# A change to a kernel

A Trainium2 kernel in raw Bass. Each change is traced through the code before it is run; then its result is given, and at the end why.

## The inputs

From the reference program:

~~~python
kernel_name = 'mk_adj_resnorm_d1_adj_r2_537992'
_drawn_inputs = setup_inputs
def setup_inputs(seed: int=0):
    np.random.seed(seed)
    _w = jnp.asarray
    def _rec_inputs():
        import jax
        import jax.numpy as jnp
        _gk = jax.random.key(seed)
        x = -0.0002422 + 1 * jax.random.normal(jax.random.fold_in(_gk, 1), (128, 128, 512), jnp.float32)
        _a = jax.random.bernoulli(jax.random.fold_in(_gk, 2), 0.125, (128, 128, 128))
        adj = _a.astype(jnp.int32)
        return (x, adj)
    x, adj = _rec_inputs()
    def _L0_gnn_setup():
        import jax, jax.numpy as jnp
        import numpy as np
        IN_DIM = 512
        OUT_DIM = 512
        BATCH = 128
        NUM_OBJS = 100
        key = jax.random.key(seed)
        k1, k2, k3, k4, k5 = jax.random.split(key, 5)
        stdv = 1.0 / np.sqrt(OUT_DIM)
        feature = jax.random.normal(k1, (BATCH, NUM_OBJS, IN_DIM), dtype=jnp.float32)
        graph = jax.random.randint(k2, (BATCH, NUM_OBJS, NUM_OBJS), 0, 2, dtype=jnp.int32)
        weight = jax.random.uniform(k3, (IN_DIM, OUT_DIM), dtype=jnp.float32, minval=-stdv, maxval=stdv)
        wq = jax.random.uniform(k4, (IN_DIM, OUT_DIM), dtype=jnp.float32, minval=-stdv, maxval=stdv)
        wk = jax.random.uniform(k5, (IN_DIM, OUT_DIM), dtype=jnp.float32, minval=-stdv, maxval=stdv)
        return {'feature': feature, 'graph': graph, 'weight': weight, 'wq': wq, 'wk': wk}
    _L0_gnn_all = _L0_gnn_setup()
    _L0_gnn_in = {k: v for k, v in _L0_gnn_all.items() if k in ('weight', 'wq', 'wk')}
    del _L0_gnn_all
    return {'x': x, 'adj': adj, 'L0_gnn_weight': _L0_gnn_in['weight'], 'L0_gnn_wq': _L0_gnn_in['wq'], 'L0_gnn_wk': _L0_gnn_in['wk']}
def setup_inputs(seed=0):
    import zlib
    import numpy as np
    out = dict(_drawn_inputs(seed))
    spreads = {}
    factors = {}
    for name, (base, spread) in spreads.items():
        noise = np.random.default_rng([zlib.crc32(name.encode()), seed]).standard_normal(out[name].shape)
        drawn = base * np.exp(spread * noise) if base else spread * noise
        out[name] = jnp.asarray(drawn.astype(out[name].dtype))
    for name, factor in factors.items():
        out[name] = (out[name] * factor).astype(out[name].dtype)
    return out
~~~

## The kernel

This version passes the check below. Parts that the changes do not touch are left out, as marked.

~~~python
from contextlib import ExitStack
import concourse.bass as bass
from concourse import mybir
F32 = mybir.dt.float32
F32R = mybir.dt.float32r
BF16 = mybir.dt.bfloat16
I32 = mybir.dt.int32
ALU = mybir.AluOpType
ACT = mybir.ActivationFunctionType
AX_X = mybir.AxisListType.X
P = 128
BANK = 512
HALF = 256
EPS = 1e-5
WARM_UP = 16
A11, A12, A22, S1, S2, S3, S4 = range(7)
PRODUCTS = (A11, S2, S1, S3, A12, A22, S4)
NTH = {k: n + 1 for n, k in enumerate(PRODUCTS)}
EACH = len(PRODUCTS)
FIRST = 2
A21 = S4
WHOLE = 8
def graph_attention_layernorm(nc, xt, x, adjt, w, wqt, wkt, out):
    pairs = xt.shape[0]
    nodes, d = x.shape[1], x.shape[2]
    chunks = d // P
    assert nodes == P and d == BANK and chunks == 4 and pairs % 4 == 0 and pairs >= 12
    rounds = pairs // 4
    x_q = x.rearrange("(q b) n d -> q n b d", b=2)
    out_q = out.rearrange("(q b) n d -> q n b d", b=2)
    ctx = ExitStack()
    with ctx:
        def sb(name, shape, dt=F32, to=ctx):
            return to.enter_context(nc.sbuf_tensor(name, shape, dt))
        def sem(name):
            return ctx.enter_context(nc.semaphore(name))
# ... lines 37 to 39 left out
        xo_hi0, xo_lo0 = sb("xo_hi0", [P, 7, 2, HALF], F32R), sb("xo_lo0", [P, 7, 2, HALF], F32R)
# ... lines 41 to 43 left out
        minus_half = sb("minus_half", [P, 2])
        ignored = sb("ignored", [P, 2])
        neg_max, row_sum, row_inv = sb("neg_max", [P, 2]), sb("row_sum", [P, 2]), sb("row_inv", [P, 2])
        x_sum = [sb(f"x_sum{s}", [P, 2]) for s in range(2)]
        neg_mean = [sb(f"neg_mean{s}", [P, 2]) for s in range(2)]
        square_sum = [sb(f"square_sum{s}", [P, 2]) for s in range(2)]
        var_eps = [sb(f"var_eps{s}", [P, 2]) for s in range(2)]
        rstd = [sb(f"rstd{s}", [P, 2]) for s in range(2)]
        offset = [sb(f"offset{s}", [P, 2]) for s in range(2)]
# ... lines 53 to 62 left out
        v_hi = [sb(f"v_hi{s}", [P, 2 * d], F32R) for s in range(2)]
        v_lo = [sb(f"v_lo{s}", [P, 2 * d], F32R) for s in range(2)]
        x_in = [sb(f"x_in{s}", [P, 2, d]) for s in range(2)]
        vt = [sb(f"vt{s}", [P, 3, HALF]) for s in range(2)]
        squares = sb("squares", [P, 2, d])
        x_in += [sb(f"x_in{s}", [P, 2, d]) for s in range(2, 4)]
        adj_in = [sb(f"adj_in{s}", [P, 2, nodes], I32) for s in range(2)]
        kept = [sb(f"kept{s}", [P, 2, nodes]) for s in range(2)]
        alpha_part = sb("alpha_part", [P, nodes])
        masked = sb("masked", [P, 2, nodes])
        expd = sb("expd", [P, 2, nodes])
        p_hi, p_lo = sb("p_hi", [P, 2, nodes], F32R), sb("p_lo", [P, 2, nodes], F32R)
        banks = ctx.enter_context(nc.psum_tensor("banks", [P, 8, BANK], F32))
        bank = [banks[:, i, :] for i in range(8)]
        v_a, v_b, v_c, y_a, y_b, y_c = bank[0:6]
        attended = bank[6:8]
        m_at = (0, 6)
        m_bank = [bank[m_at[i // 2] + i % 2] for i in range(chunks)]
        first_banks = (y_a, y_b), (v_c, y_c)
        def each_chunk(t, blocks):
            return t[:, blocks, :, :].rearrange("p k c n -> p c k n")
        def block_of(t, h, g):
            return t[:, 2 * h - 2:2 * h, (g - 1) * HALF:g * HALF]
        def m_block(h, g):
            return banks[:, m_at[h - 1]:m_at[h - 1] + 2, (g - 1) * HALF:g * HALF]
        def v_cols(t, s):
            return t[:, P:P + HALF] if s == 0 else t[:, 0:HALF]
        def alpha_cols(t, s):
            return t[:, 0:P] if s == 0 else t[:, HALF:HALF + P]
        def raw_of(r, k):
            if isinstance(r, int) and r * 4 + k in (2, 3):
                return early_raw[k % 2]
            return raw[k % 2]
        def each_pair(t):
            return t.rearrange("p (a b) -> p a b" if len(t.shape) == 2 else "p n (a b) -> p n a b", b=P)
        def both_slots(t):
            return each_pair(t)[:, ::3, :] if len(t.shape) == 2 else each_pair(t)[:, :, ::3, :]
# ... lines 100 to 103 left out
        x_loaded = [sem(f"x_loaded{s}") for s in range(4)]
        stored = [sem(f"stored{s}") for s in range(4)]
        m_done, y_done, v_done, attn_done = sem("m_done"), sem("y_done"), sem("v_done"), sem("attn_done")
# ... lines 107 to 114 left out
        wt_done, w_hi_done, wt_hi_done = sem("wt_done"), sem("w_hi_done"), sem("wt_hi_done")
        w_split, wt_split = sem("w_split"), sem("wt_split")
        x_hi_done = [sem(f"x_hi_done{s}") for s in range(2)]
        y_s1, y_c11_hi, y_c11_copied, y_hi_done = sem("y_s1"), sem("y_c11_hi"), sem("y_c11_copied"), sem("y_hi_done")
        v_s1, v_c11_hi, v_rest_hi, alpha_copied = sem("v_s1"), sem("v_c11_hi"), sem("v_rest_hi"), sem("alpha_copied")
        exp_done, p_hi_done, squared, normalised = sem("exp_done"), sem("p_hi_done"), sem("squared"), sem("normalised")
        x_lo_a = [sem(f"x_lo_a{s}") for s in range(2)]
        y_u2, y_u3, y_c22, y_c21, y_c12, y_c11_lo = (
            sem("y_u2"), sem("y_u3"), sem("y_c22"), sem("y_c21"), sem("y_c12"), sem("y_c11_lo"))
        v_u2, v_u3, v_c22, v_c21, v_c12, v_c11_lo, v_rest_lo = (
            sem("v_u2"), sem("v_u3"), sem("v_c22"), sem("v_c21"), sem("v_c12"), sem("v_c11_lo"), sem("v_rest_lo"))
        y_d_second, y_dc21_lo = sem("y_d_second"), sem("y_dc21_lo")
        alpha_added, masked_done, max_done, inv_done, p_lo_done = (
            sem("alpha_added"), sem("masked_done"), sem("max_done"), sem("inv_done"), sem("p_lo_done"))
        residual_done, mean_done, var_done = sem("residual_done"), sem("mean_done"), sem("var_done")
        x_sums = [sem(f"x_sums{s}") for s in range(2)]
        x_lo_s = [sem(f"x_lo_s{s}") for s in range(2)]
        y_d_first, y_lo_done = sem("y_d_first"), sem("y_lo_done")
        kept_done, rstd_done, offset_done = sem("kept_done"), sem("rstd_done"), sem("offset_done")
        M_NTH = {A11: 1, A12: 3, S4: 4, S1: 5, S2: 6, S3: 7, A22: 8}
        M_B12 = 2
        M_PARTS, W_PARTS, WT_PARTS = 8, 3, 3
        def there(r, k):
            return not isinstance(r, int) or 0 <= 4 * r + k < pairs
        def seven(r, k):
            return there(r, k) and (not isinstance(r, int) or 4 * r + k >= FIRST)
        block = ctx.enter_context(nc.Block())
        @block.sync
        def _(sp):
            def load_raw(r, k):
                sp.dma_start(raw_of(r, k)[:, 0:4, :], xt[r * 4 + k, :, :, :]).then_inc(raw_loaded[k % 2], 16)
            def next_raw(r, k):
                sp.wait_ge(x_lo_a[k % 2], (r * 2 + k // 2 - 1) * 2)
                sp.wait_ge(x_lo_s[k % 2], (r * 2 + k // 2 - 1) * 2)
                load_raw(r, k)
            def half(r, k):
                q = r * 4 + k
                if there(r, k + 2):
                    if there(r, k):
                        sp.wait_ge(kept_done, q + 1)
                    sp.dma_start(adj_in[k % 2][:, :, :], adjt[q + 2, :, :, :]).then_inc(adj_loaded[k % 2], 16)
                if k % 2 == 0 and seven(r, k) and there(r, k + 5):
                    next_raw(r, k + 5)
                if there(r, k - 2):
                    sp.wait_ge(normalised, q - 1)
                    s = (k - 2) % 4
                    sp.dma_start(out_q[q - 2, :, :, :], x_in[s][:, :, :]).then_inc(stored[s], 16)
                if there(r, k + 1):
                    s = (k + 1) % 4
                    if there(r, k - 3):
                        sp.wait_ge(stored[s], (r + (k + 1) // 4) * 16)
                    elif q == 1:
                        sp.wait_ge(w_split, W_PARTS)
                        sp.wait_ge(wt_split, WT_PARTS)
                    sp.dma_start(x_in[s][:, :, :], x_q[q + 1, :, :, :]).then_inc(x_loaded[s], 16)
                if k % 2 == 0 and there(r, k) and there(r, k + 6):
                    next_raw(r, k + 6)
            for o in range(chunks):
                sp.dma_start(wqt_raw[:, o, :], wqt[:, o, :]).then_inc(wqk_loaded[o], 16)
                if o >= 2:
                    sp.dma_start(wkt_raw[:, o, :], wkt[:, o, :]).then_inc(wqk_loaded[o], 16)
            for k in range(2):
                load_raw(0, k)
            sp.dma_start(w_raw[:, :, :], w).then_inc(w_loaded, 16)
            sp.wait_ge(wqk_split, 2 * chunks)
            for k in range(2, 4):
                sp.wait_ge(raw_loaded[k % 2], 16)
                load_raw(0, k)
            for k in range(4, 6):
                sp.wait_ge(first_x_lo[k % 2], 3)
                sp.wait_ge(raw_loaded[k % 2], 32)
                load_raw(0, k)
            sp.wait_ge(wt_split, 1)
            half(-1, 2)
            sp.wait_ge(m_split, M_PARTS)
            sp.wait_ge(x_lo_a[1], 2)
            sp.wait_ge(x_lo_s[1], 2)
            half(-1, 3)
            for k in range(4):
                half(0, k)
            with sp.Fori(1, rounds - 2) as r:
                for k in range(4):
                    half(r, k)
            for k in range(4):
                half(rounds - 2, k)
            for k in range(4):
                half(rounds - 1, k)
            half(rounds, 0)
            for b in range(2):
                sp.wait_ge(normalised, pairs + b)
                sp.dma_start(out_q[pairs - 1, :, b, :], x_in[3][:, b, :]).then_inc(stored[3], 16)
            for s in range(4):
                sp.wait_ge(stored[s], rounds * 16 + (16 if s == 3 else 0))
        @block.tensor
        def _(pe):
            def product(to, left, right, opens):
                (l_hi, l_lo), (r_hi, r_lo) = left, right
                for c in range(2):
                    for n, (lt, rt) in enumerate([(l_hi, r_hi), (l_hi, r_lo), (l_lo, r_hi)]):
                        last = nc.tensor.matmul(to, lt[:, c, :], rt[:, c, :], start=opens and c == n == 0,
                                                stop=c == 1 and n == 2, skip_group_check=not opens)
                return last
            def y_product(k, j, s, to, opens=False):
                cols = slice(j * P, (j + 1) * P)
                return product(to[:, 0:HALF], (m_hi[:, k, :, cols], m_lo[:, k, :, cols]),
                               (xo_hi[s][:, k, :, :], xo_lo[s][:, k, :, :]), opens).then_inc(y_done, 1)
            def v_product(k, slot, s, to, opens=False):
                nodes_of = slice(slot * P, (slot + 1) * P)
                left = xo_hi[s][:, k, :, nodes_of], xo_lo[s][:, k, :, nodes_of]
                if k in (A11, A12, A22, S1):
                    cols = slice(slot * P, slot * P + HALF + P)
                    to, right = to[:, 0:HALF + P], (wy_hi[:, k, :, cols], wy_lo[:, k, :, cols])
                else:
                    to, right = v_cols(to, slot), (wr_hi[:, k - S2, :, :], wr_lo[:, k - S2, :, :])
                return product(to, left, right, opens).then_inc(v_done, 1)
            def whole_y(k, j, right, to, opens=False):
                cols = slice(j * P, (j + 1) * P)
                blocks = slice(A11, A21 + 1, A21 - A11) if right == 0 else slice(A12, A22 + 1)
                return product(to.rearrange("p (a b) -> p a b", a=2), (m_hi[:, k, :, cols], m_lo[:, k, :, cols]),
                               (each_chunk(xo_hi[0], blocks), each_chunk(xo_lo[0], blocks)), opens
                               ).then_inc(first_y_done, 1)
            def whole_v(k, beside, slot, to, alpha, opens=False):
                nodes_of = slice(slot * P, (slot + 1) * P)
                left = xo_hi[0][:, k, :, nodes_of], xo_lo[0][:, k, :, nodes_of]
# ... lines 239 to 241 left out
            def first_step(j):
                one, other = first_banks[j]
                if j == 0:
                    for pp in range(2):
                        pe.wait_ge(first_x_lo[pp], 2)
                    pe.wait_ge(m_split, M_NTH[A11])
                whole_y(A11, j, 0, one, opens=True)
                if j == 0:
# ... lines 250 to 313 left out
            def half(r, k):
# ... lines 315 to 369 left out
                if has_v:
                    pe.wait_ge(v_s1, n + 1)
                    pe.wait_ge(y_lo_done, group * 3 + 3)
                    v_product(A12, slot, s, v_a)
                if has_y:
# ... lines 375 to 391 left out
                if has_y:
# ... lines 393 to 395 left out
                    y_product(S4, j, s_next, y_c)
            def attend(r, k):
                q = r * 4 + k
                s = k % 2
                pe.wait_ge(p_lo_done, q + 1)
                if seven(r, k):
                    pe.wait_ge(v_c11_lo, q - FIRST + 1)
                    pe.wait_ge(v_rest_lo, q - FIRST + 1)
                else:
                    pe.wait_ge(first_v_lo, 3 * (q + 1))
                if there(r, k - 1):
                    pe.wait_ge(residual_done, q * 2)
                for b in range(2):
                    cols = slice(b * d, (b + 1) * d)
                    terms = [(p_hi, v_hi[s]), (p_hi, v_lo[s]), (p_lo, v_hi[s])]
                    for n, (p, v) in enumerate(terms):
                        last = nc.tensor.matmul(attended[b], p[:, b, :], v[:, cols], start=n == 0, stop=n == 2)
                    last.then_inc(attn_done, 1)
            pe.wait_ge(zeros_set, 1)
            for _ in range(WARM_UP):
                nc.tensor.matmul(bank[2], zeros[:, 0:P], zeros[:, :], start=True, stop=True)
            def m_products(o, i):
                c = slice(i * P, (i + 1) * P)
                for n, (a, b) in enumerate([(wq_hi, wk_hi), (wq_hi, wk_lo), (wq_lo, wk_hi)]):
                    last = nc.tensor.matmul(m_bank[i], a[:, o, c], b[:, o, :], start=o == n == 0,
                                            stop=o == chunks - 1 and n == 2)
                return last
            for o in range(2):
                pe.wait_ge(wqk_split, 2 * (o + 1))
                for i in range(chunks):
                    m_products(o, i)
            for i in range(chunks):
                for o in range(2, chunks):
                    if i == 0:
                        pe.wait_ge(wqk_split, 2 * (o + 1))
                    last = m_products(o, i)
                last.then_inc(m_done, 1)
            for j in range(2):
                first_step(j)
            for k in range(2):
                first_half(k)
            for k in range(2, 4):
                half(0, k)
            with pe.Fori(1, rounds - 2) as r:
                for k in range(4):
                    half(r, k)
            for k in range(4):
                half(rounds - 2, k)
            for k in range(4):
                half(rounds - 1, k)
            attend(rounds, -1)
        @block.scalar
        def _(act):
            def free_of(r, k, whole, nth):
                q = r * 4 + k
                if seven(r, k - 4):
                    act.wait_ge(v_done, (q - 4 - FIRST) * EACH + NTH[nth])
                elif there(r, k - 4) and whole:
                    act.wait_ge(first_v_done, (q - 4) * WHOLE + whole)
            def x_hi_a11(r, k):
                s, pp = k // 2 % 2, k % 2
                act.wait_ge(raw_loaded[pp], (r * 2 + k // 2 + 1) * 16)
                free_of(r, k, 3, A11)
                nc.scalar.copy(xo_hi[s][:, A11, :, pp * P:(pp + 1) * P],
                               raw_of(r, k)[:, 1, :].rearrange("p (c n) -> p c n", c=2)).then_inc(x_hi_done[pp], 1)
            def x_hi_s123(r, k):
# ... lines 462 to 477 left out
            def y_s1_copy(r, k):
                m, j = r * 4 + k - FIRST, k % 2
                act.wait_ge(y_done, m * EACH + NTH[A11])
                if seven(r, k - 2):
                    before = r * 2 + k // 2 - 2
                    act.wait_ge(y_lo_done, before * 3 + 2 + j)
                    if j == 1:
                        act.wait_ge(y_dc21_lo, before + 1)
                nc.scalar.copy(yt[j][:, 3, :], y_a[:, 0:HALF]).then_inc(y_s1, 1)
            def y_c11(r, k):
                m, j = r * 4 + k - FIRST, k % 2
# ... lines 489 to 521 left out
            def v_rest(r, k):
                n, s = r * 4 + k - FIRST, k % 2
                act.wait_ge(v_c12, n + 1)
                nc.scalar.copy(v_hi[s][:, HALF:2 * d], vt[s][:, :, :].rearrange("p k n -> p (k n)")).then_inc(v_rest_hi, 1)
# ... lines 526 to 531 left out
            def exponent(r, k):
                q = r * 4 + k
                act.wait_ge(max_done, q + 1)
                if there(r, k - 1):
                    act.wait_ge(p_lo_done, q)
                for b in range(2):
                    last = nc.scalar.activation(expd[:, b, :], masked[:, b, :], ACT.Exp, bias=neg_max[:, b:b + 1],
                                                accum_out=row_sum[:, b:b + 1])
                last.then_inc(exp_done, 1)
# ... lines 541 to 548 left out
            def square(r, k):
                q, s, t = r * 4 + k, k % 4, k % 2
                act.wait_ge(residual_done, q * 2 + 2)
                if there(r, k - 2):
                    act.wait_ge(offset_done, q - 1)
                nc.scalar.activation(neg_mean[t][:, :], x_sum[t][:, :], ACT.Copy, scale=-1.0 / d).then_inc(mean_done, 1)
                act.wait_ge(mean_done, q + 1)
                for b in range(2):
                    last = nc.scalar.activation(squares[:, b, :], x_in[s][:, b, :], ACT.Square, bias=neg_mean[t][:, b:b + 1],
                                                accum_out=square_sum[t][:, b:b + 1])
                last.then_inc(squared, 1)
# ... lines 560 to 566 left out
            def half(r, k):
                j = k % 2
                if seven(r, k - 1) and there(r, k):
                    v_rest(r, k - 1)
                if there(r, k):
                    v_s1_copy(r, k)
                if j == 0 and there(r, k):
                    y_hi_c12(r, k + 1)
                if there(r, k + 2):
                    y_s1_copy(r, k + 2)
                if there(r, k + 4):
                    x_hi_a11(r, k + 4)
                if there(r, k - 1):
                    exponent(r, k - 1)
                    if not there(r, k):
                        v_rest(r, k - 1)
                if there(r, k):
                    copy_alpha(r, k)
                if there(r, k - 1):
                    p_high(r, k - 1)
                if j == 1 and there(r, k + 1):
                    y_hi_first_slot(r, k + 1)
                if there(r, k - 2):
                    square(r, k - 2)
                if there(r, k + 4):
                    x_hi_s123(r, k + 4)
                if there(r, k):
                    v_c11(r, k)
                if there(r, k + 2):
                    y_c11(r, k + 2)
                if there(r, k - 2):
                    normalise(r, k - 2)
                if there(r, k + 4):
                    x_hi_a2(r, k + 4)
                if j == 1 and there(r, k + 1):
                    y_hi_second_slot(r, k + 1)
                if j == 1 and there(r, k + 2):
                    y_hi_d_c21(r, k + 2)
                if there(r, k + 4):
                    x_hi_s4(r, k + 4)
# ... lines 607 to 677 left out
            act.wait_ge(wt_done, 4)
            nc.scalar.copy(wr_hi[:, 0:2, :, :], wt[:, 2:4, :, :]).then_inc(wt_hi_done, 1)
            x_hi_a11(0, 4)
            x_hi_s123(0, 4)
            first_v_c22(0)
            y_c11(0, 2)
            nc.scalar.copy(wr_hi[:, S4 - S2, :, :], block_of(w_raw, 2, 2)).then_inc(w_hi_done, 1)
            first_v_c11(0)
            first_v_c12_c21(0)
# ... lines 687 to 698 left out
            act.wait_ge(first_v_done, WHOLE + 6)
            w_t_hi(A22)
            first_v_c11(1)
            y_hi_second_slot(0, 2)
            first_v_c12_c21(1)
            x_hi_a2(0, 5)
            y_hi_d_c21(0, 3)
            x_hi_s4(0, 5)
            for k in range(2, 4):
                half(0, k)
            with act.Fori(1, rounds - 2) as r:
                for k in range(4):
                    half(r, k)
            for k in range(4):
                half(rounds - 2, k)
            for k in range(4):
                half(rounds - 1, k)
            half(rounds, 0)
            for b in range(2):
                one = slice(b, b + 1)
                act.wait_ge(residual_done, pairs * 2 - 1 + b)
                act.wait_ge(offset_done, pairs - 2)
                nc.scalar.activation(neg_mean[1][:, one], x_sum[1][:, one], ACT.Copy, scale=-1.0 / d).then_inc(mean_done, 1)
                act.wait_ge(mean_done, pairs + b)
                nc.scalar.activation(squares[:, b, :], x_in[3][:, b, :], ACT.Square, bias=neg_mean[1][:, one],
                                     accum_out=square_sum[1][:, one]).then_inc(squared, 1)
            for b in range(2):
                one = slice(b, b + 1)
                act.wait_ge(offset_done, pairs + b)
                nc.scalar.activation(x_in[3][:, b, :], x_in[3][:, b, :], ACT.Identity, bias=offset[1][:, one],
                                     scale=rstd[1][:, one]).then_inc(normalised, 1)
        @block.vector
        def _(dve):
            def low(lo, whole, hi):
                return nc.vector.tensor_tensor(lo, whole, hi.bitcast(F32), ALU.subtract)
            def add(to, one, other):
                return nc.vector.tensor_tensor(to, one, other, ALU.add)
            def x_lo_part(r, k, k0, k1, nth, done):
                s, pp = k // 2 % 2, k % 2
                n = slice(pp * P, (pp + 1) * P)
                dve.wait_ge(x_hi_done[pp], (r * 2 + k // 2 - 1) * 4 + nth)
                low(xo_lo[s][:, k0:k1, :, n], raw_of(r, k)[:, k0 + 1:k1 + 1, :].rearrange("p k (c n) -> p k c n", c=2),
                    xo_hi[s][:, k0:k1, :, n]).then_inc(done[pp], 1)
            def y_u2_add(r, k):
                m, j = r * 4 + k - FIRST, k % 2
                dve.wait_ge(y_s1, m + 1)
                dve.wait_ge(y_done, m * EACH + NTH[S2])
                add(yt[j][:, 1, :], y_b[:, 0:HALF], yt[j][:, 3, :]).then_inc(y_u2, 1)
            def y_u3_c22(r, k):
                m, j = r * 4 + k - FIRST, k % 2
                dve.wait_ge(y_done, m * EACH + NTH[S3])
                add(yt[j][:, 2, :], y_b[:, 0:HALF], yt[j][:, 3, :]).then_inc(y_u3, 1)
                dve.wait_ge(y_u3, m + 1)
                add(yt[j][:, 2, :], y_c[:, 0:HALF], yt[j][:, 2, :]).then_inc(y_c22, 1)
            def y_c11_low(r, k):
                j = k % 2
                dve.wait_ge(y_c11_hi, r * 4 + k - FIRST + 1)
                if j == 0:
                    dve.wait_ge(y_c11_copied, r * 2 + k // 2)
                    low(wy_lo[:, 0, 0, 0:P], y_a[:, 0:P], wy_hi[:, 0, 0, 0:P]).then_inc(y_c11_lo, 1)
                else:
                    low(both_slots(wy_lo[:, 0, 1, :]), each_pair(y_a[:, 0:HALF]), both_slots(wy_hi[:, 0, 1, :])
                        ).then_inc(y_c11_lo, 1)
            def y_c21_add(r, k):
                m, j = r * 4 + k - FIRST, k % 2
                dve.wait_ge(y_done, m * EACH + NTH[A22])
                add(yt[j][:, 3, :], y_b[:, 0:HALF], yt[j][:, 3, :]).then_inc(y_c21, 1)
            def y_diff(r, k):
                dve.wait_ge(y_c21, r * 4 + k - FIRST + 1)
                nc.vector.tensor_tensor(yt[1][:, 2, :], yt[1][:, 2, :], yt[1][:, 3, :], ALU.subtract).then_inc(y_d_second, 1)
            def y_lo_d_c21(r, k):
                dve.wait_ge(y_hi_done, (r * 2 + k // 2 - 1) * 4 + 3)
# ... lines 771 to 798 left out
            def keep(b, alpha, t):
                return nc.vector.scalar_tensor_tensor(out=masked[:, b, :], in0=alpha, scalar=0.0, in1=kept[t][:, b, :],
                                                      op0=ALU.max, op1=ALU.mult)
            def mask_first(r, k):
                q, s = r * 4 + k, k % 2
                dve.wait_ge(v_c11_hi, q - FIRST + 1)
                dve.wait_ge(kept_done, q + 1)
                if there(r, k - 1):
                    dve.wait_ge(exp_done, q)
                keep(0, alpha_cols(v_a, s), s)
# ... lines 809 to 817 left out
            def row_max(r, k):
                q = r * 4 + k
                dve.wait_ge(masked_done, q + 1)
                nc.vector.tensor_reduce(neg_max[:, :], masked[:, :, :], AX_X, ALU.max, negate=True).then_inc(max_done, 1)
            def v_rest_low(r, k):
                q, s = r * 4 + k, k % 2
                dve.wait_ge(v_rest_hi, q - FIRST + 1)
                low(v_lo[s][:, HALF:2 * d], vt[s][:, :, :].rearrange("p k n -> p (k n)"), v_hi[s][:, HALF:2 * d]
                    ).then_inc(v_rest_lo, 1)
            def divide(r, k):
                q = r * 4 + k
                dve.wait_ge(exp_done, q + 1)
                nc.vector.reciprocal(row_inv[:, :], row_sum[:, :]).then_inc(inv_done, 1)
            def p_low(r, k):
                q = r * 4 + k
                dve.wait_ge(p_hi_done, q + 1)
                for b in range(2):
                    last = nc.vector.scalar_tensor_tensor(out=p_lo[:, b, :], in0=expd[:, b, :], scalar=row_inv[:, b:b + 1],
                                                          in1=p_hi[:, b, :].bitcast(F32), op0=ALU.mult, op1=ALU.subtract)
                last.then_inc(p_lo_done, 1)
# ... lines 838 to 847 left out
            def variance(r, k):
                q, t = r * 4 + k, k % 2
                dve.wait_ge(squared, q + 1)
                nc.vector.tensor_scalar(var_eps[t][:, :], square_sum[t][:, :], 1.0 / d, EPS, ALU.mult, ALU.add
                                        ).then_inc(var_done, 1)
# ... lines 853 to 980 left out
            dve.wait_ge(w_hi_done, 3)
            low(wr_lo[:, S4 - S2, :, :], block_of(w_raw, 2, 2), wr_hi[:, S4 - S2, :, :]).then_inc(w_split, 1)
            first_v_c12_c21(0)
            row_max(0, 0)
# ... lines 985 to 992 left out
            y_c11_low(0, 3)
            residual(0, 0)
            y_c21_add(0, 3)
            y_diff(0, 3)
            first_v_c11(1)
            first_v_c12_c21(1)
            y_lo_d_c21(0, 3)
            x_lo_part(0, 5, A12, S1, 3, x_lo_a)
            for k in range(2, 4):
                half(0, k)
            with dve.Fori(1, rounds - 2) as r:
                for k in range(4):
                    half(r, k)
            for k in range(4):
                half(rounds - 2, k)
            for k in range(4):
                half(rounds - 1, k)
            half(rounds, 0)
            for b in range(2):
                dve.wait_ge(squared, pairs + b)
                nc.vector.tensor_scalar(var_eps[1][:, b:b + 1], square_sum[1][:, b:b + 1], 1.0 / d, EPS, ALU.mult, ALU.add
                                        ).then_inc(var_done, 1)
        @block.gpsimd
        def _(pool):
            def low(lo, whole, hi):
                return nc.gpsimd.tensor_tensor(lo, whole, hi.bitcast(F32), ALU.subtract)
            def s1_s3(r, k):
                pp, t = k % 2, raw_of(r, k)
                pool.wait_ge(raw_loaded[pp], (r * 2 + k // 2 + 1) * 16)
                nc.gpsimd.tensor_tensor(t[:, 4, :], t[:, 0, :], t[:, 3, :], ALU.add).then_inc(x_sums[pp], 1)
                nc.gpsimd.tensor_tensor(t[:, 6, :], t[:, 1, :], t[:, 0, :], ALU.subtract).then_inc(x_sums[pp], 1)
            def s2_s4(r, k):
                pp, t = k % 2, raw_of(r, k)
                pool.wait_ge(x_sums[pp], (r * 2 + k // 2 - 1) * 4 + 1)
                nc.gpsimd.tensor_tensor(t[:, 5, :], t[:, 4, :], t[:, 1, :], ALU.subtract).then_inc(x_sums[pp], 1)
                pool.wait_ge(x_sums[pp], (r * 2 + k // 2 - 1) * 4 + 3)
                nc.gpsimd.tensor_tensor(t[:, 7, :], t[:, 2, :], t[:, 5, :], ALU.subtract).then_inc(x_sums[pp], 1)
            def x_lo_part(r, k, k0, k1, nth):
                s, pp = k // 2 % 2, k % 2
                n = slice(pp * P, (pp + 1) * P)
                pool.wait_ge(x_hi_done[pp], (r * 2 + k // 2 - 1) * 4 + nth)
                low(xo_lo[s][:, k0:k1, :, n], raw[pp][:, k0 + 1:k1 + 1, :].rearrange("p k (c n) -> p k c n", c=2),
                    xo_hi[s][:, k0:k1, :, n]).then_inc(x_lo_s[pp], 1)
            def y_diff(r, k):
                pool.wait_ge(y_c21, r * 4 + k - FIRST + 1)
                nc.gpsimd.tensor_tensor(yt[0][:, 2, :], yt[0][:, 2, :], yt[0][:, 3, :], ALU.subtract).then_inc(y_d_first, 1)
            def y_lo_first_slot(r, k):
                pool.wait_ge(y_hi_done, (r * 4 + k - FIRST) * 2 + 1)
                low(wy_lo[:, 1:4, 0, 0:P], yt[0][:, 1:4, 0:P], wy_hi[:, 1:4, 0, 0:P]).then_inc(y_lo_done, 1)
            def y_lo_second_slot(r, k):
                pool.wait_ge(y_hi_done, (r * 4 + k - FIRST) * 2 + 2)
                low(wy_lo[:, 0:4, 0, 3 * P:BANK], yt[0][:, 0:4, P:HALF], wy_hi[:, 0:4, 0, 3 * P:BANK]
                    ).then_inc(y_lo_done, 1)
            def y_lo_c12(r, k):
                pool.wait_ge(y_hi_done, (r * 4 + k - FIRST - 1) * 2 + 4)
                low(both_slots(wy_lo[:, 1, 1, :]), each_pair(yt[1][:, 1, :]), both_slots(wy_hi[:, 1, 1, :])
                    ).then_inc(y_lo_done, 1)
            def edges_here(r, k):
                q, s = r * 4 + k, k % 2
                pool.wait_ge(adj_loaded[s], (r * 2 + k // 2 + 1) * 16)
                if there(r, k - 2):
                    pool.wait_ge(masked_done, q - 1)
            def keep(r, k):
                s = k % 2
                nc.gpsimd.tensor_scalar(kept[s][:, :, :], adj_in[s][:, :, :], 0.0, 0.0, ALU.is_equal, ALU.is_equal
                                        ).then_inc(kept_done, 1)
            def root(r, k):
                q, t = r * 4 + k, k % 2
                pool.wait_ge(var_done, q + 1)
                if there(r, k - 2):
                    pool.wait_ge(normalised, q - 1)
                nc.gpsimd.tensor_tensor(rstd[t][:, :], var_eps[t][:, :], minus_half[:, :], ALU.pow).then_inc(rstd_done, 1)
                pool.wait_ge(rstd_done, q + 1)
                nc.gpsimd.tensor_tensor(offset[t][:, :], neg_mean[t][:, :], rstd[t][:, :], ALU.mult).then_inc(offset_done, 1)
            def half(r, k):
                j = k % 2
                if there(r, k):
                    edges_here(r, k)
                if j == 1 and there(r, k + 1):
                    y_diff(r, k + 1)
                if j == 0 and seven(r, k):
                    y_lo_c12(r, k + 1)
                if there(r, k):
                    keep(r, k)
                if j == 0 and there(r, k - 1) and there(r, k + 3):
                    x_lo_part(r, k + 3, S4, S4 + 1, 4)
                if j == 1 and there(r, k + 1):
                    y_lo_first_slot(r, k + 1)
                if there(r, k - 2):
                    root(r, k - 2)
                if there(r, k + 4):
                    x_lo_part(r, k + 4, S1, S4, 2)
                if there(r, k + 5):
                    s1_s3(r, k + 5)
                if j == 1 and there(r, k + 1):
                    y_lo_second_slot(r, k + 1)
                if there(r, k + 5):
                    s2_s4(r, k + 5)
                if j == 0 and there(r, k + 4):
                    x_lo_part(r, k + 4, S4, S4 + 1, 4)
            nc.gpsimd.memset(minus_half[:, :], -0.5).then_inc(half_set, 1)
            nc.gpsimd.memset(zeros[:, :], 0.0).then_inc(zeros_set, 1)
            for k in range(2, 4):
                s1_s3(0, k)
                s2_s4(0, k)
            pool.wait_ge(w_loaded, 16)
            nc.gpsimd.tensor_tensor(wt[:, 1, :, :], block_of(w_raw, 1, 2), block_of(w_raw, 1, 1), ALU.subtract
                                    ).then_inc(wt_done, 1)
            nc.gpsimd.tensor_tensor(wt[:, 3, :, :], block_of(w_raw, 2, 2), block_of(w_raw, 1, 2), ALU.subtract
                                    ).then_inc(wt_done, 1)
            pool.wait_ge(wt_done, 1)
            nc.gpsimd.tensor_tensor(wt[:, 2, :, :], block_of(w_raw, 2, 2), wt[:, 1, :, :], ALU.subtract
                                    ).then_inc(wt_done, 1)
            pool.wait_ge(wt_done, 3)
            nc.gpsimd.tensor_tensor(wt[:, 0, :, :], block_of(w_raw, 2, 1), wt[:, 2, :, :], ALU.subtract
                                    ).then_inc(wt_done, 1)
            s1_s3(0, 4)
            s2_s4(0, 4)
            pool.wait_ge(half_set, 1)
            pool.wait_ge(wt_hi_done, 1)
            low(wr_lo[:, 0:2, :, :], wt[:, 2:4, :, :], wr_hi[:, 0:2, :, :]).then_inc(wt_split, 1)
            half(0, 0)
            cols = slice(P, P + HALF)
            for k, nth in ((S1, 2), (A22, 3)):
                if k == A22:
                    half(0, 1)
                pool.wait_ge(wt_hi_done, nth)
                low(wy_lo[:, k, :, cols], wt[:, k - A22, :, :], wy_hi[:, k, :, cols]).then_inc(wt_split, 1)
            for k in range(2, 4):
                half(0, k)
            with pool.Fori(1, rounds - 2) as r:
                for k in range(4):
                    half(r, k)
            for k in range(4):
                half(rounds - 2, k)
            for k in range(4):
                half(rounds - 1, k)
            half(rounds, 0)
            for b in range(2):
                one = slice(b, b + 1)
                pool.wait_ge(var_done, pairs + b)
                pool.wait_ge(normalised, pairs - 2)
                nc.gpsimd.tensor_tensor(rstd[1][:, one], var_eps[1][:, one], minus_half[:, one], ALU.pow).then_inc(rstd_done, 1)
                pool.wait_ge(rstd_done, pairs + b)
                nc.gpsimd.tensor_tensor(offset[1][:, one], neg_mean[1][:, one], rstd[1][:, one], ALU.mult
                                        ).then_inc(offset_done, 1)
def kernel(x, adj, L0_gnn_weight, L0_gnn_wq, L0_gnn_wk):
    import numpy as np
    import concourse.bacc as bacc
    from concourse.bass_utils import run_bass_kernel_spmd
    x, adj = np.asarray(x), np.asarray(adj)
    batch, nodes, d = x.shape
    pairs, chunks = batch // 2, d // P
    def rows_in_chunks(m):
        m = np.asarray(m)
        return np.ascontiguousarray(m.reshape(chunks, P, m.shape[1]).transpose(1, 0, 2))
    halves = x.reshape(pairs, 2, nodes, 2, 2, P).transpose(0, 5, 1, 3, 4, 2)
    quarters = np.stack([halves[:, :, 1, 0], halves[:, :, 0, 0], halves[:, :, 0, 1], halves[:, :, 1, 1]], axis=2)
    arrays = {
        "xt": np.ascontiguousarray(quarters).reshape(pairs, P, 4, 2 * nodes),
        "x": np.ascontiguousarray(x),
# ... lines 1154 to 1159 left out
    args = {k: nc.dram_tensor(f"in_{k}", a.shape, mybir.dt.from_np(a.dtype), kind="ExternalInput").ap()
            for k, a in arrays.items()}
    out = nc.dram_tensor("out_y", x.shape, F32, kind="ExternalOutput").ap()
# ... lines 1163 to 1166 left out
~~~

## The check

Each version is built for the chip and then run in the instruction-level simulator with its race detector on. The run must end, and the outputs must be finite and agree with the reference within bounds. A version can fail by a data race, a semaphore race, a deadlock, NaN or inf, wrong values, a read of memory that it has not written, or a refusal by the build. The simulator fills memory that was never written with NaN and refuses most reads of bytes that still belong to an earlier tile.

## Change 1, to the kernel above

~~~diff
--- before.py
+++ after.py
@@ -17,6 +17,8 @@
 PRODUCTS = (A11, S2, S1, S3, A12, A22, S4)
 NTH = {k: n + 1 for n, k in enumerate(PRODUCTS)}
 EACH = len(PRODUCTS)
+LAST_PRODUCTS = (A11, S1, A12, A22, S2, S4, S3)
+LAST_NTH = {k: n + 1 for n, k in enumerate(LAST_PRODUCTS)}
 FIRST = 2
 A21 = S4
 WHOLE = 8
@@ -81,6 +83,8 @@
         first_banks = (y_a, y_b), (v_c, y_c)
         def each_chunk(t, blocks):
             return t[:, blocks, :, :].rearrange("p k c n -> p c k n")
+        last_attended = v_a, v_b
+        last_p_hi, last_p_lo = xo_hi0[:, 0, :, 0:P], xo_lo0[:, 0, :, 0:P]
         def block_of(t, h, g):
             return t[:, 2 * h - 2:2 * h, (g - 1) * HALF:g * HALF]
         def m_block(h, g):
@@ -127,6 +131,12 @@
         alpha_added, masked_done, max_done, inv_done, p_lo_done = (
             sem("alpha_added"), sem("masked_done"), sem("max_done"), sem("inv_done"), sem("p_lo_done"))
         residual_done, mean_done, var_done = sem("residual_done"), sem("mean_done"), sem("var_done")
+        last_u2, last_u3, last_c21 = sem("last_u2"), sem("last_u3"), sem("last_c21")
+        last_u5, last_c12, last_c22 = sem("last_u5"), sem("last_c12"), sem("last_c22")
+        last_c11_lo, last_v_hi, last_v_lo = sem("last_c11_lo"), sem("last_v_hi"), sem("last_v_lo")
+        last_normalised = [sem(f"last_normalised{i}") for i in range(4)]
+        last_mean, last_centred, last_squared, last_var, last_rstd = (
+            sem("last_mean"), sem("last_centred"), sem("last_squared"), sem("last_var"), sem("last_rstd"))
         x_sums = [sem(f"x_sums{s}") for s in range(2)]
         x_lo_s = [sem(f"x_lo_s{s}") for s in range(2)]
         y_d_first, y_lo_done = sem("y_d_first"), sem("y_lo_done")
@@ -197,11 +207,13 @@
                     half(r, k)
             for k in range(4):
                 half(rounds - 2, k)
-            for k in range(4):
+            for k in range(3):
                 half(rounds - 1, k)
-            half(rounds, 0)
+            for i in range(2):
+                sp.wait_ge(last_normalised[i], 1)
+                sp.dma_start(out_q[pairs - 3 + i, :, :, :], x_in[1 + i][:, :, :]).then_inc(stored[1 + i], 16)
             for b in range(2):
-                sp.wait_ge(normalised, pairs + b)
+                sp.wait_ge(last_normalised[2 + b], 1)
                 sp.dma_start(out_q[pairs - 1, :, b, :], x_in[3][:, b, :]).then_inc(stored[3], 16)
             for s in range(4):
                 sp.wait_ge(stored[s], rounds * 16 + (16 if s == 3 else 0))
@@ -411,6 +423,39 @@
                     for n, (p, v) in enumerate(terms):
                         last = nc.tensor.matmul(attended[b], p[:, b, :], v[:, cols], start=n == 0, stop=n == 2)
                     last.then_inc(attn_done, 1)
+            def last_half():
+                q, group = pairs - 1, rounds * 2 - 2
+                n = q - FIRST
+                pe.wait_ge(y_c11_lo, n + 1)
+                pe.wait_ge(y_lo_done, group * 3 + 2)
+                pe.wait_ge(v_c11_lo, n)
+                v_product(A11, 1, 1, v_a, opens=True)
+                pe.wait_ge(v_c12, n)
+                pe.wait_ge(y_dc21_lo, group + 1)
+                v_product(S1, 1, 1, v_c, opens=True)
+                pe.wait_ge(v_s1, n + 1)
+                pe.wait_ge(y_lo_done, group * 3 + 3)
+                v_product(A12, 1, 1, v_a)
+                v_product(A22, 1, 1, y_a, opens=True)
+                pe.wait_ge(v_c21, n)
+                pe.wait_ge(alpha_added, n)
+                v_product(S2, 1, 1, v_b, opens=True)
+                pe.wait_ge(y_c21, n + 1)
+                v_product(S4, 1, 1, y_b, opens=True)
+                pe.wait_ge(y_c12, n + 1)
+                v_product(S3, 1, 1, y_c, opens=True)
+                attend(rounds - 1, 2)
+                pe.wait_ge(p_lo_done, q + 1)
+                pe.wait_ge(last_c11_lo, 1)
+                pe.wait_ge(masked_done, q + 1)
+                pe.wait_ge(last_u2, 1)
+                for b in range(2):
+                    pe.wait_ge(last_v_lo, b + 1)
+                    cols = slice(b * d, (b + 1) * d)
+                    terms = [(last_p_hi, v_hi[1]), (last_p_hi, v_lo[1]), (last_p_lo, v_hi[1])]
+                    for t, (p, v) in enumerate(terms):
+                        last = nc.tensor.matmul(last_attended[b], p[:, b, :], v[:, cols], start=t == 0, stop=t == 2)
+                    last.then_inc(attn_done, 1)
             pe.wait_ge(zeros_set, 1)
             for _ in range(WARM_UP):
                 nc.tensor.matmul(bank[2], zeros[:, 0:P], zeros[:, :], start=True, stop=True)
@@ -441,9 +486,9 @@
                     half(r, k)
             for k in range(4):
                 half(rounds - 2, k)
-            for k in range(4):
+            for k in range(3):
                 half(rounds - 1, k)
-            attend(rounds, -1)
+            last_half()
         @block.scalar
         def _(act):
             def free_of(r, k, whole, nth):
@@ -711,22 +756,43 @@
                     half(r, k)
             for k in range(4):
                 half(rounds - 2, k)
-            for k in range(4):
+            for k in range(3):
                 half(rounds - 1, k)
-            half(rounds, 0)
+            q, n, r = pairs - 1, pairs - 1 - FIRST, rounds - 1
+            v_rest(r, 2)
+            act.wait_ge(v_done, n * EACH + LAST_NTH[A11])
+            act.wait_ge(v_rest_lo, n - 1)
+            nc.scalar.copy(vt[1][:, 1, :], v_cols(v_a, 1)).then_inc(v_s1, 1)
+            exponent(r, 2)
+            act.wait_ge(v_done, n * EACH + LAST_NTH[S1])
+            act.wait_ge(alpha_added, n)
+            nc.scalar.copy(alpha_part[:, :], alpha_cols(v_c, 1)).then_inc(alpha_copied, 1)
+            p_high(r, 2)
+            act.wait_ge(v_done, n * EACH + LAST_NTH[A12])
+            act.wait_ge(attn_done, q * 2 - 2)
+            nc.scalar.copy(v_hi[1][:, 0:HALF], v_cols(v_a, 1)).then_inc(v_c11_hi, 1)
+            square(r, 1)
+            exponent(r, 3)
+            act.wait_ge(inv_done, q + 1)
             for b in range(2):
-                one = slice(b, b + 1)
-                act.wait_ge(residual_done, pairs * 2 - 1 + b)
-                act.wait_ge(offset_done, pairs - 2)
-                nc.scalar.activation(neg_mean[1][:, one], x_sum[1][:, one], ACT.Copy, scale=-1.0 / d).then_inc(mean_done, 1)
-                act.wait_ge(mean_done, pairs + b)
-                nc.scalar.activation(squares[:, b, :], x_in[3][:, b, :], ACT.Square, bias=neg_mean[1][:, one],
-                                     accum_out=square_sum[1][:, one]).then_inc(squared, 1)
-            for b in range(2):
-                one = slice(b, b + 1)
-                act.wait_ge(offset_done, pairs + b)
-                nc.scalar.activation(x_in[3][:, b, :], x_in[3][:, b, :], ACT.Identity, bias=offset[1][:, one],
-                                     scale=rstd[1][:, one]).then_inc(normalised, 1)
+                last = nc.scalar.activation(last_p_hi[:, b, :], expd[:, b, :], ACT.Identity, scale=row_inv[:, b:b + 1])
+            last.then_inc(p_hi_done, 1)
+            act.wait_ge(last_c12, 1)
+            nc.scalar.copy(v_hi[1][:, HALF:d], vt[1][:, 0, :]).then_inc(last_v_hi, 1)
+            act.wait_ge(last_c21, 1)
+            act.wait_ge(last_c22, 1)
+            nc.scalar.copy(v_hi[1][:, d:2 * d], vt[1][:, 1:3, :].rearrange("p k n -> p (k n)")).then_inc(last_v_hi, 1)
+            square(r, 2)
+            one = slice(0, 1)
+            act.wait_ge(residual_done, q * 2 + 1)
+            act.wait_ge(offset_done, q - 1)
+            nc.scalar.activation(neg_mean[1][:, one], x_sum[1][:, one], ACT.Copy, scale=-1.0 / d).then_inc(mean_done, 1)
+            act.wait_ge(mean_done, q + 1)
+            nc.scalar.activation(squares[:, 0, :], x_in[3][:, 0, :], ACT.Square, bias=neg_mean[1][:, one],
+                                 accum_out=square_sum[1][:, one]).then_inc(squared, 1)
+            act.wait_ge(offset_done, q + 1)
+            nc.scalar.activation(x_in[3][:, 0, :], x_in[3][:, 0, :], ACT.Identity, bias=offset[1][:, one],
+                                 scale=rstd[1][:, one]).then_inc(last_normalised[2], 1)
         @block.vector
         def _(dve):
             def low(lo, whole, hi):
@@ -1005,13 +1071,77 @@
                     half(r, k)
             for k in range(4):
                 half(rounds - 2, k)
-            for k in range(4):
+            for k in range(3):
                 half(rounds - 1, k)
-            half(rounds, 0)
+            q, n, r = pairs - 1, pairs - 1 - FIRST, rounds - 1
+            row_max(r, 2)
+            v_rest_low(r, 2)
+            divide(r, 2)
+            p_low(r, 2)
+            mask_first(r, 3)
+            dve.wait_ge(v_done, n * EACH + LAST_NTH[A22])
+            dve.wait_ge(alpha_copied, n + 1)
+            add(masked[:, 1, :], alpha_cols(y_a, 1), alpha_part[:, :]).then_inc(alpha_added, 1)
+            dve.wait_ge(alpha_added, n + 1)
+            keep(1, masked[:, 1, :], 1).then_inc(masked_done, 1)
+            row_max(r, 3)
+            p1, u2, u3 = vt[1][:, 1, :], vt[1][:, 0, :], vt[1][:, 2, :]
+            dve.wait_ge(v_s1, n + 1)
+            dve.wait_ge(v_done, n * EACH + LAST_NTH[S2])
+            add(u2, v_cols(v_b, 1), p1).then_inc(last_u2, 1)
+            dve.wait_ge(last_u2, 1)
+            dve.wait_ge(v_done, n * EACH + LAST_NTH[S3])
+            add(u3, v_cols(y_c, 1), u2).then_inc(last_u3, 1)
+            add(u2, v_cols(v_c, 1), u2).then_inc(last_u5, 1)
+            divide(r, 3)
+            dve.wait_ge(last_u5, 1)
+            add(u2, v_cols(y_b, 1), u2).then_inc(last_c12, 1)
+            dve.wait_ge(last_u3, 1)
+            add(p1, v_cols(y_a, 1), u3).then_inc(last_c21, 1)
+            dve.wait_ge(last_c21, 1)
+            add(u3, v_cols(v_c, 1), u3).then_inc(last_c22, 1)
+            low(v_lo[1][:, 0:HALF], v_cols(v_a, 1), v_hi[1][:, 0:HALF]).then_inc(last_c11_lo, 1)
+            dve.wait_ge(p_hi_done, q + 1)
             for b in range(2):
-                dve.wait_ge(squared, pairs + b)
-                nc.vector.tensor_scalar(var_eps[1][:, b:b + 1], square_sum[1][:, b:b + 1], 1.0 / d, EPS, ALU.mult, ALU.add
-                                        ).then_inc(var_done, 1)
+                last = nc.vector.scalar_tensor_tensor(out=last_p_lo[:, b, :], in0=expd[:, b, :], scalar=row_inv[:, b:b + 1],
+                                                      in1=last_p_hi[:, b, :].bitcast(F32), op0=ALU.mult, op1=ALU.subtract)
+            last.then_inc(p_lo_done, 1)
+            variance(r, 1)
+            dve.wait_ge(last_v_hi, 1)
+            low(v_lo[1][:, HALF:d], vt[1][:, 0, :], v_hi[1][:, HALF:d]).then_inc(last_v_lo, 1)
+            dve.wait_ge(last_v_hi, 2)
+            low(v_lo[1][:, d:2 * d], vt[1][:, 1:3, :].rearrange("p k n -> p (k n)"), v_hi[1][:, d:2 * d]).then_inc(last_v_lo, 1)
+            residual(r, 2)
+            dve.wait_ge(x_loaded[3], rounds * 16)
+            dve.wait_ge(mean_done, q - 1)
+            for b in range(2):
+                dve.wait_ge(attn_done, q * 2 + b + 1)
+                nc.vector.scalar_tensor_tensor(out=x_in[3][:, b, :], in0=last_attended[b], scalar=0.0, in1=x_in[3][:, b, :],
+                                               op0=ALU.add, op1=ALU.add, accum_out=x_sum[1][:, b:b + 1]
+                                               ).then_inc(residual_done, 1)
+            variance(r, 2)
+            one, batch = slice(1, 2), x_in[3][:, 1, :]
+            dve.wait_ge(residual_done, pairs * 2)
+            dve.wait_ge(offset_done, q - 1)
+            nc.vector.tensor_scalar(neg_mean[1][:, one], x_sum[1][:, one], -1.0 / d, 0.0, ALU.mult, ALU.add).then_inc(last_mean, 1)
+            dve.wait_ge(last_mean, 1)
+            nc.vector.tensor_scalar(batch, batch, neg_mean[1][:, one], 0.0, ALU.add, ALU.add).then_inc(last_centred, 1)
+            dve.wait_ge(last_centred, 1)
+            nc.vector.scalar_tensor_tensor(out=squares[:, 1, :], in0=batch, scalar=1.0, in1=batch, op0=ALU.mult, op1=ALU.mult,
+                                           accum_out=square_sum[1][:, one]).then_inc(last_squared, 1)
+            dve.wait_ge(squared, q + 1)
+            nc.vector.tensor_scalar(var_eps[1][:, 0:1], square_sum[1][:, 0:1], 1.0 / d, EPS, ALU.mult, ALU.add
+                                    ).then_inc(var_done, 1)
+            dve.wait_ge(last_squared, 1)
+            nc.vector.tensor_scalar(var_eps[1][:, one], square_sum[1][:, one], 1.0 / d, EPS, ALU.mult, ALU.add
+                                    ).then_inc(last_var, 1)
+            dve.wait_ge(offset_done, q)
+            for b in range(2):
+                last = nc.vector.tensor_scalar(x_in[2][:, b, :], x_in[2][:, b, :], rstd[0][:, b:b + 1], offset[0][:, b:b + 1],
+                                               ALU.mult, ALU.add)
+            last.then_inc(last_normalised[1], 1)
+            dve.wait_ge(last_rstd, 1)
+            nc.vector.tensor_scalar(batch, batch, rstd[1][:, one], 0.0, ALU.mult, ALU.add).then_inc(last_normalised[3], 1)
         @block.gpsimd
         def _(pool):
             def low(lo, whole, hi):
@@ -1125,17 +1255,26 @@
                     half(r, k)
             for k in range(4):
                 half(rounds - 2, k)
-            for k in range(4):
+            for k in range(3):
                 half(rounds - 1, k)
-            half(rounds, 0)
+            edges_here(rounds - 1, 3)
+            keep(rounds - 1, 3)
+            root(rounds - 1, 1)
+            pool.wait_ge(offset_done, pairs - 2)
             for b in range(2):
-                one = slice(b, b + 1)
-                pool.wait_ge(var_done, pairs + b)
-                pool.wait_ge(normalised, pairs - 2)
-                nc.gpsimd.tensor_tensor(rstd[1][:, one], var_eps[1][:, one], minus_half[:, one], ALU.pow).then_inc(rstd_done, 1)
-                pool.wait_ge(rstd_done, pairs + b)
-                nc.gpsimd.tensor_tensor(offset[1][:, one], neg_mean[1][:, one], rstd[1][:, one], ALU.mult
-                                        ).then_inc(offset_done, 1)
+                last = nc.gpsimd.tensor_scalar(x_in[1][:, b, :], x_in[1][:, b, :], rstd[1][:, b:b + 1], offset[1][:, b:b + 1],
+                                               ALU.mult, ALU.add)
+            last.then_inc(last_normalised[0], 1)
+            root(rounds - 1, 2)
+            one = slice(0, 1)
+            pool.wait_ge(var_done, pairs)
+            pool.wait_ge(last_normalised[0], 1)
+            nc.gpsimd.tensor_tensor(rstd[1][:, one], var_eps[1][:, one], minus_half[:, one], ALU.pow).then_inc(rstd_done, 1)
+            pool.wait_ge(rstd_done, pairs)
+            nc.gpsimd.tensor_tensor(offset[1][:, one], neg_mean[1][:, one], rstd[1][:, one], ALU.mult).then_inc(offset_done, 1)
+            one = slice(1, 2)
+            pool.wait_ge(last_var, 1)
+            nc.gpsimd.tensor_tensor(rstd[1][:, one], var_eps[1][:, one], minus_half[:, one], ALU.pow).then_inc(last_rstd, 1)
 def kernel(x, adj, L0_gnn_weight, L0_gnn_wq, L0_gnn_wk):
     import numpy as np
     import concourse.bacc as bacc
~~~

### Trace

1. The diff in order.
 - Constants: `LAST_PRODUCTS` puts the last pair's products in the order A11, S1, A12, A22, S2, S4, S3.
 - Aliases: `last_attended` is banks 0 and 1; `last_p_hi`/`last_p_lo` are `xo_hi0/xo_lo0[:, 0, :, 0:P]`, shape [P,2,P].
 - Semaphores: 18 new ones, all named `last_*`.
 - SP: the last two halves are dropped, and the last three pairs are stored on `last_normalised`.
 - PE: `last_half` uses banks 0 to 5, then attends twice.
 - ACT, DVE and Pool: straight-line tails replace `half(rounds-1,3)` and `half(rounds,0)`. Normalisation is spread over Pool (x_in[1]), DVE (x_in[2] and row 1 of x_in[3]) and ACT (row 0 of x_in[3]).
 Notation: q = pairs-1 and n = q-2.

2. PE operands. With slot 1, the `wy` columns are 128:512. `v_cols` is then 0:256 and alpha is 256:384. A11 needs chunk 0 from `y_lo_second_slot` (`y_lo_done` group*3+2) and chunk 1 from `y_c11_lo` n+1. S1 and A22 need `y_dc21_lo` group+1. A12 needs `y_lo_done` group*3+3. Group is rounds*2-2, the last of rounds*2-1 groups, so 3*group+3 is the final total. All of these are reachable and present. `xo_hi[1]` is right for k=3.

3. Are banks 3, 4 and 5 free?
 - y_a: the last reader is `y_c11_low`, covered by `y_c11_lo` n+1, which follows ACT's copy through `y_c11_hi`. `y_s1` is older.
 - y_b: the last printed reader is `y_c21_add`, waited with `y_c21` n+1.
 - y_c: `y_c12` n+1 is waited.
 Nothing writes these as y banks afterwards, since no pair follows. Free.

4. Are v_a, v_b and v_c free from pair q-1? The waits are `v_c11_lo` n, `v_c12` n, and `v_c21` n with `alpha_added` n. The earlier bank assignment for v and the order of mask_first against v_c11_low lie in lines left out. The y side, which is the same scheme, puts S2, S3 and A22 in b and S1 and S4 in c, and its last readers then match these waits. Nothing printed contradicts them.

5. Algebra on DVE: u2 = A11+S2, u3 = u2+S3, u5 = u2+S1, c12 = u5+S4, c21 = u3+A22, c22 = u3+S1. These are the same sums as the y path. The S4 bank y_b is read without its own wait, but S3 is last in `LAST_PRODUCTS`, so `v_done` n*7+7 covers it. Alpha of batch 1 is S1 alpha plus A22 alpha, taken from y_a and `alpha_part`: one PSUM input, legal. The dependent reads wait on last_u2, last_u3 and last_u5, and c22's overwrite of u3 waits on last_c21. u5 overwrites u2 just after u3 reads it. Both instructions are on VectorE, and no wait stands between them; the hazard is write-after-read.

6. vt[1] reuse: ACT's copy into slot 1 waits `v_rest_lo` n-1, so pair q-2 was read by both ACT and DVE. v_hi[1] is overwritten after `attn_done` 2q-2, which is both batches of pair q-2. The v_lo[1] writes follow `v_c11_hi` n+1, so that wait carries over. The destination blocks are c12 in 256:512 and c21|c22 in 512:1024, the same layout that `v_rest` uses. Closed.

7. Could attention into v_a or v_b collide with a reader? Readers of v_a are ACT's vt copy (`v_s1`), ACT's v_hi copy (`v_c11_hi`, seen by DVE), mask_first (`masked_done` q+1) and DVE's `low` (`last_c11_lo`). The v_b reader is u2 (`last_u2`). PE waits on all of the final ones. While DVE reads bank 0 in the last residual, PE is writing bank 1. No shared bank.

8. `last_p_hi` in xo_hi0: pairs k=0,1 were its users, and their v products finished before the last pair's `v_done` values that precede `inv_done` q+1. It is F32R, sliced to [P,128], and used as stationary like `p_hi`. ACT's Identity has a per-partition scale and the default bias. ACT and DVE may both write it or its partner in SBUF. `expd`, `row_sum` and `row_inv` are guarded: `exponent(r,3)` waits `p_lo_done` q, and divide waits `exp_done` q+1. neg_max is rewritten only after `exp_done` q, through mask_first.

9. Counts for the tails.
 - `mean_done`: square(r,1) gives q-1, square(r,2) gives q, and the extra one gives q+1, as waited. `squared` runs the same way.
 - `var_done`: q-1, q, then q+1 = pairs, which Pool waits.
 - `rstd_done`/`offset_done`: root(r,1) gives q-1, root(r,2) gives q, and row 0 gives q+1.
 - root(r,2) needs `normalised` q-2. ACT's half(rounds-1,2) normalises pair q-3, so the count is exactly q-2. No later wait asks for more.
 - `residual_done`: 2q after residual(r,2), then 2q+1 and 2q+2 = pairs*2.

10. SP: dropping half(.,3) removes only the store of k=1, because loads for k+1 or later do not exist there. x_in[3] was loaded in half(.,2), so `x_loaded[3]` reaches rounds*16. Stores of pairs-3 and pairs-2 use x_in[1] and x_in[2]. Final totals are rounds*16 and, for slot 3, rounds*16+16. Matched.

11. Statistics races.
 - ACT writes column 0 and DVE column 1 of neg_mean[1] and square_sum[1], both after `offset_done` q-1.
 - `squares[:, 1, :]` written by DVE follows ACT's square(r,2), because variance(r,2) waits `squared` q.
 - x_sum[1] is rewritten after `mean_done` q-1.
 - rstd[1] column 0 is rewritten after `last_normalised[0]`. Column 1 comes later on Pool.
 - DVE's read of rstd[1] column 1 waits `last_rstd`.
 Row 1 is x+neg_mean, then times rstd, which equals the other rows' formula. The squared sum uses accum_out with op1 mult; the Trainium skill does not say which operation that accumulator applies, and nothing printed shows it failing.

12. Is there a cycle?
 - ACT: v_rest(r,2), v_s1, exponent(r,2), alpha, p_high(r,2), c11, square(r,1), exponent(r,3).
 - DVE meets max, divide and p_low for pair q-1 first, then mask_first, A22, row_max(r,3), the sums u2, u3 and u5, divide, and the sums c12, c21 and c22.
 - PE issues all seven products on waits from earlier halves plus `v_s1`. attend(r,2) needs only `p_lo_done` q, v_lo of q-1 and `residual_done` 2(q-1).
 - The last attend needs `last_v_lo`, which precedes residual(r,2) on DVE.
 - Pool's keep(.,3) needs `masked_done` q-1. root(r,1) needs variance(r,1), which DVE reaches after p_lo, and ACT's square(r,1) is already past.
 - At the end: DVE var for row 0, Pool offset, ACT normalise. `last_var` precedes DVE's wait on `last_rstd`.
 No cycle. Whether the hidden DVE half already does row_max(k) is left out, but the start sequence and ACT's exponent(r,k-1) suit row_max(k-1).

13. Space: only aliases are added, and the semaphores stay under the 256 on the core, of which some are reserved.

14. No fault is found in the printed lines. The riskiest new access is attention into v_a and v_b, closed by `last_c11_lo`, `masked_done` and `last_u2`. The residual doubt is in the left-out lines of step 4 and the accumulator of step 11. The forecast is that it passes.

Verdict before the run: it passes the check (chance of passing: 82 in 100).

### Result

The version passed the check. It also gave the right result on a Trainium2 chip.

## Why change 1 passed

A near version failed with a data race:

~~~text
RaceCondition: Single-core race (core 0)
WRITE(neg_mean1) without proper synchronization with prior op READ(neg_mean1) which is Pool instruction #694, but this WRITE is only synchronized with Pool instructions through #692.
Prior Instruction I-4698 :  PL TensorTensor wait:S[rstd_done]>=62 out=[dt.float32@offset1_set:[[2, 128], [1, 2]]] in=[dt.float32@neg_mean1_set:[[2, 128], [1, 2]], dt.float32@rstd1_set:[[2, 128], [1, 2]]] op=AluOpType.mult  update:S[offset_done]++1
[cut]
~~~

From that version to this one:

~~~diff
--- before.py
+++ after.py
@@ -1123,4 +1123,5 @@
             one, batch = slice(1, 2), x_in[3][:, 1, :]
             dve.wait_ge(residual_done, pairs * 2)
+            dve.wait_ge(offset_done, q - 1)
             nc.vector.tensor_scalar(neg_mean[1][:, one], x_sum[1][:, one], -1.0 / d, 0.0, ALU.mult, ALU.add).then_inc(last_mean, 1)
             dve.wait_ge(last_mean, 1)
@@ -1135,6 +1136,4 @@
             nc.vector.tensor_scalar(var_eps[1][:, one], square_sum[1][:, one], 1.0 / d, EPS, ALU.mult, ALU.add
                                     ).then_inc(last_var, 1)
-            dve.wait_ge(last_var, 1)
-            nc.vector.tensor_tensor(rstd[1][:, one], var_eps[1][:, one], minus_half[:, one], ALU.mult).then_inc(last_rstd, 1)
             dve.wait_ge(offset_done, q)
             for b in range(2):
@@ -1274,4 +1273,7 @@
             pool.wait_ge(rstd_done, pairs)
             nc.gpsimd.tensor_tensor(offset[1][:, one], neg_mean[1][:, one], rstd[1][:, one], ALU.mult).then_inc(offset_done, 1)
+            one = slice(1, 2)
+            pool.wait_ge(last_var, 1)
+            nc.gpsimd.tensor_tensor(rstd[1][:, one], var_eps[1][:, one], minus_half[:, one], ALU.pow).then_inc(last_rstd, 1)
 def kernel(x, adj, L0_gnn_weight, L0_gnn_wq, L0_gnn_wk):
     import numpy as np
~~~

The easiest place to break is DVE's write of `neg_mean[1][:, one]`, column 1. With 64 pairs, q is 63, and the previous user of `neg_mean[1]` is pair 61. Pool's `root(rounds-1, 1)` reads both its columns for `offset[1]`.

The order is kept by `dve.wait_ge(offset_done, q - 1)`, that is 62, the value that multiply's increment reaches. The near version lacked this line. Its message names the pair's prior op: Pool #694, waiting `rstd_done` >= 62 and reading `neg_mean1` over two columns. DVE was ordered only through #692.

Nothing else in DVE's stream gave that order. `residual_done` is DVE's own. `variance(r, 2)` waits `squared` 63, whose ACT producer, `square(r, 2)`, waits `offset_done` only for 61. ACT's own wait for 62 guards column 0 and reaches DVE through `squared` q+1, which stands after the write.

The near version also formed `rstd` on DVE with `ALU.mult` by `minus_half`. Here Pool does it with `ALU.pow` after `last_var`, and DVE waits `last_rstd`. That message says nothing of the old multiply's value, so its effect is not run.

The deciding rule, that a write must be ordered after another engine's read of the same bytes, comes from the message. The Trainium skill agrees that engines synchronise only through semaphores.

The trace in hindsight. The forecast was right. Step 11 decided it: "both after `offset_done` q-1" is the very wait the near version lacked, though the step did not name the Pool reader it holds off. Step 14 ranked attention into v_a and v_b as riskier; the near version shows a closer call at `neg_mean[1]`. Steps 4 and 12 rested partly on left-out lines, the v bank assignment and the position of `row_max`. The pass settles, for the simulator and for the chip run, that those places and the accumulator of `scalar_tensor_tensor` with `op1=ALU.mult` gave right results.

To carry over. When a tail moves part of a statistic's computation to another engine, find the last reader of the whole small buffer, all columns included, and check that the new writer is ordered after that read before writing, by a wait that covers that reader's increment directly or through other waits, not by an earlier count or a later wait.
